# A change to a kernel

A Trainium2 kernel in raw Bass. Each change is traced through the code before it is run; then its result is given, and at the end why.

## The inputs

From the reference program:

~~~python
kernel_name = 'mk_adaln_ffn_d2_seqx_r8_7a10b1'
~~~

The reference program's inputs, by name, type and shape:

~~~text
x: float32 [128, 32, 128]
cond_8: float32 [128, 8]
L0_cond_W_base: float32 [128, 128]
L0_cond_b_base: float32 [128]
L0_cond_As: float32 [8, 16, 128]
L0_cond_Bs: float32 [8, 128, 16]
L0_ffn_weight: float32 [128, 128]
L0_ffn_gamma: float32 [128]
L0_ffn_beta: float32 [128]
L1_cond_skill_gate: float32 [8, 128, 512]
L1_cond_skill_up: float32 [8, 128, 512]
L1_cond_skill_down: float32 [8, 512, 128]
L1_cond_shared_gate: float32 [128, 512]
L1_cond_shared_up: float32 [128, 512]
L1_cond_shared_down: float32 [512, 128]
L1_ffn_w_gate: float32 [384, 128]
L1_ffn_w_up: float32 [384, 128]
L1_ffn_w_down: float32 [128, 384]
~~~

## The kernel

This version passes the check below. Parts that the changes do not touch are left out, as marked.

~~~python
from contextlib import ExitStack
import concourse.bass as bass
from concourse import mybir
F32 = mybir.dt.float32
F32R = mybir.dt.float32r
BF16 = mybir.dt.bfloat16
I32 = mybir.dt.int32
I16 = mybir.dt.int16
U16 = mybir.dt.uint16
U32 = mybir.dt.uint32
ALU = mybir.AluOpType
ACT = mybir.ActivationFunctionType
X = mybir.AxisListType.X
ADD, SUB, MUL = ALU.add, ALU.subtract, ALU.mult
RMAX = bass.bass_isa.ReduceOp.max
T = 32
E = 8
NT = 70
NSLOT = 288
CH = 18
RM = 12582912.0
EARLY = 3
class Queue:
    def __init__(self, sem):
        self.sem, self.n, self.items = sem, 0, []
    def do(self, fn, *waits, sig=True):
        self.n += bool(sig)
        self.items.append((waits, fn, self.sem if sig else None, 1))
        return (self.sem, self.n)
    def dma(self, fn, sem, count, *waits):
        self.items.append((waits, fn, sem, 16))
        return (sem, 16 * count)
    def wait(self, *waits):
        self.items.append((waits, None, None, 0))
    def emit(self, eng):
        seen = {}
        for waits, fn, sem, by in self.items:
            for s, v in waits:
                if v > seen.get(s.name, 0):
                    eng.wait_ge(s, v)
                    seen[s.name] = v
            if fn is not None:
                ins = fn(eng)
                if sem is not None:
                    ins.then_inc(sem, by)
def program(nc, x, cond, Wb, bb, As, Bs, fw, gamma, beta, sg, su, sd, hg, hu, hd, wg, wu, wd, out):
    ctx = ExitStack()
    with ctx:
        base = 16512
        off = [base]
        def at(name, shape, dt, o=None):
            n = 2 if dt in (BF16, I16, U16) else 4
            for d in shape[1:]:
                n *= d
            n = (n + 31) // 32 * 32
            if o is None:
                o = off[0]
                off[0] += n
            assert o + n <= 229344, (name, o + n)
            return nc.alloc_sbuf_tensor_at(name, shape, dt, offset=o)
        def sem(name):
            return ctx.enter_context(nc.semaphore(name))
        ps = ctx.enter_context(nc.psum_tensor("ps", [128, 4096], F32))
        bank = [ps[:, 512 * i:512 * i + 512] for i in range(8)]
        X1h = at("X1h", [128, T, 128], F32R)
        X1l = at("X1l", [128, T, 128], F32R)
        identF = at("identF", [128, 128], F32)
        identR = at("identR", [128, 128], F32R)
        WQ = at("WQ", [128, 9, 128], F32)
        Pm = at("Pm", [128, NSLOT], F32R)
        S = at("S", [128, 192], F32)
# ... lines 72 to 77 left out
        WD = at("WD", [128, 2, E * 512], F32R)
        RB = off[0]
        xin = at("xin", [128, T, 128], F32)
        xnT = at("xnT", [128, T * 128], F32)
        xTh = at("xTh", [128, 3, 512], F32R)
        xTl = at("xTl", [128, 3, 512], F32R)
        hs = at("hs", [128, 512], F32)
        hTh = at("hTh", [128, 2, 512], F32R)
        hTl = at("hTl", [128, 2, 512], F32R)
        xn = at("xn", [128, 2, 512], F32)
        zs = at("zs", [128, 512], F32)
        stg = at("stg", [128, 4, 512], F32)
        WbTh = at("WbTh", [128, 128], F32R)
        WbTl = at("WbTl", [128, 128], F32R)
        AsTh = at("AsTh", [128, 128], F32R)
        AsTl = at("AsTl", [128, 128], F32R)
        BTh = at("BTh", [128, 128], F32R)
        BTl = at("BTl", [128, 128], F32R)
        w2T = at("w2T", [128, 128], F32)
        tern = at("tern", [128, 128], BF16)
        qT = at("qT", [128, T * 128], BF16, RB + 32768)
        o = RB + 16384
        wbr = at("wbr", [128, 128], F32, o)
        asr = at("asr", [128, 128], F32, o + 512)
        bsr = at("bsr", [128, 128], F32, o + 1024)
        w2r = at("w2r", [128, 128], F32, o + 1536)
        o += 8192
        fwr = at("fwr", [128, 128], F32, o)
        tneg = at("tneg", [128, 128], F32, o + 512)
        tpos = at("tpos", [128, 128], F32, o + 1024)
        tsc = at("tsc", [128, 128], F32, o + 1536)
        ones = at("ones", [128, 128], F32, o + 2048)
        tri = at("tri", [128, 128], F32, o + 2560)
        iof = at("iof", [128, NSLOT], F32, o + 3072)
        tmpP = at("tmpP", [128, NSLOT], F32, o + 4224)
        ioi = at("ioi", [128, NSLOT], I32, o + 5376)
        etF = at("etF", [1, 72], F32, o + 6528)
        ST = at("ST", [128, 2, 52], F32, o + 7168)
        o = RB
        XW = CH * 128
        xg = [[at("xgh0", [128, XW], F32R, o + 40960), at("xgh1", [128, XW], F32R, o)],
              [at("xgl0", [128, XW], F32R, o + 50176), at("xgl1", [128, XW], F32R, o + 9216)]]
        Hb = at("Hb", [128, 2, 512], F32, o + 18432)
        HTh = at("HTh", [128, 2, 512], F32R, o + 22528)
        HTl = at("HTl", [128, 2, 512], F32R, o + 26624)
# ... lines 123 to 127 left out
        SD = at("SD", [128, 2, 512], F32R, o + 67584)
        C = at("C", [128, T, 128], F32, R1)
        G0 = at("G0", [128, T, 128], F32, R1 + 16384)
# ... lines 131 to 136 left out
        U = at("U", [128, 3, 4096], F32, R1 + 49152)
        G = at("G", [128, 3, 4096], F32, RB)
# ... lines 139 to 147 left out
        UF = at("UF", [128, 6, 1024], F32, R1 + 73728)
# ... lines 149 to 151 left out
        yscr = nc.dram_tensor("yscr", (4 * NT, 4096), F32, kind="Internal").ap()
        pe, act, dve, pool, sp = (Queue(sem(n)) for n in ("s_pe", "s_act", "s_dve", "s_pool", "s_sp"))
        def tr(o_, i_, id_):
            return lambda e: e.transpose(o_, i_, id_)
        def mm(o_, l, r, start, stop):
            return lambda e: e.matmul(o_, l, r, start=start, stop=stop, skip_group_check=True)
        def cp(o_, i_):
            return lambda e: e.tensor_copy(o_, i_)
        def acp(o_, i_, func=ACT.Copy, **kw):
            return lambda e: e.activation(o_, i_, func, **kw)
        def tt(o_, a, b, op):
            return lambda e: e.tensor_tensor(o_, a, b, op)
        def ts(o_, a, s1, s2, op0, op1=ALU.bypass):
            return lambda e: e.tensor_scalar(o_, a, s1, s2, op0, op1)
        def stt(o_, a, s, b, op0, op1):
            return lambda e: e.scalar_tensor_tensor(out=o_, in0=a, scalar=s, in1=b, op0=op0, op1=op1)
        def red(o_, i_, op, absv=False):
            return lambda e: e.tensor_reduce(o_, i_, X, op, apply_absolute_value=absv)
        def split(src, hi, lo, *waits, free=()):
            a = act.do(acp(hi, src), *waits, *free)
            return a, dve.do(tt(lo, src, hi.bitcast(F32), SUB), a, *waits, *free)
        s_in = [sem(f"s_in{i}") for i in range(8)]
        s_stg = [sem(f"s_stg{i}") for i in range(4)]
        l_x, l_stg, stg_free = [], {}, {}
        def load_w(n):
            e_, m, b = n // 3, n % 3, n % 4
            src = (sg, su, sd)[m][e_]
            dst = stg[:, b, :]
            if m == 2:
                src, dst = src.rearrange("(c p) h -> p c h", p=128), dst.rearrange("p (c h) -> p c h", c=4)
            l_stg[n] = sp.dma(lambda e: e.dma_start(dst, src), s_stg[b], n // 4 + 1, *opt(stg_free, n - 4))
        def opt(d, k):
            return (d[k],) if k in d else ()
        l_cond = act.dma(lambda e: e.dma_start(S[:, 0:8], cond), s_in[0], 1)
        act.dma(lambda e: e.dma_start(asr[:, :], As.rearrange("e r c -> (e r) c")), s_in[1], 1)
        act.dma(lambda e: e.dma_start(bsr[:, :].rearrange("o (e r) -> o e r", e=E), Bs.rearrange("e o r -> o e r")), s_in[1], 2)
        l_w0 = act.dma(lambda e: e.dma_start(wbr[:, :], Wb), s_in[1], 3)
        def load_x(j):
            k = sem(f"s_x{j}")
            l_x.append(sp.dma(lambda e, j=j: e.dma_start(xin[:, 8 * j:8 * j + 8, :], x[:, 8 * j:8 * j + 8, :]), k, 1))
# ... lines 192 to 199 left out
        l_fw = sp.dma(lambda e: e.dma_start(S[:, 9:10], beta.rearrange("(n a) -> n a", a=1)), s_in[2], 4)
# ... lines 201 to 206 left out
        k0 = pool.do(lambda e: e.memset(tri[:, :], 1.0))
        k_id = pool.do(lambda e: e.affine_select(out=identF[:, :], in_=identF[:, :], compare_op=ALU.not_equal, fill=1.0,
                                                 base=0, pattern=[[-1, 128]], channel_multiplier=1), k0)
        k_tri = pool.do(lambda e: e.affine_select(out=tri[:, :], in_=tri[:, :], compare_op=ALU.is_gt, fill=0.0,
                                                  base=0, pattern=[[1, 128]], channel_multiplier=-1), k0)
        nw = 0
        def split_w(count):
            nonlocal nw
            for n in range(nw, min(nw + count, 3 * E)):
                e_, m, b = n // 3, n % 3, n % 4
                ws = slice(512 * e_, 512 * e_ + 512)
                hi, lo = ((WMh[m][:, ws], WMl[m][:, ws]) if m < 2 else (WD[:, 0, ws], WD[:, 1, ws]))
                if n % 3 == 2 and n > 4:
                    a = pool.do(ts(hi, stg[:, b, :], 1.0, 0.0, MUL, ADD), l_stg[n])
                else:
                    a = act.do(acp(hi, stg[:, b, :]), l_stg[n])
                stg_free[n] = pool.do(tt(lo, stg[:, b, :], hi.bitcast(F32), SUB), a)
                if n + 4 < 3 * E:
                    load_w(n + 4)
                nw = n + 1
        tok = {}
# ... lines 228 to 284 left out
            tok["P"] = dve.do(stt(Pm[:, :], iof[:, :], S[:, 43:44], tmpP[:, :], ALU.is_equal, ADD), (dve.sem, dve.n))
# ... lines 286 to 313 left out
        routing = route()
        def fill(k=1):
            for _ in range(k):
                next(routing, None)
        d_rm = dve.do(lambda e: e.memset(S4[:, 36:37], RM))
        RMC = S4[:, 36:37]
        fill(1)
        split_w(1)
        pe.do(tr(bank[7][:, 0:128], wbr[:, :], identF[:, :]), l_w0, k_id, sig=False)
        pe.do(tr(bank[7][:, 128:256], asr[:, :], identF[:, :]), sig=False)
        p_ = pe.do(tr(bank[7][:, 256:384], bsr[:, :], identF[:, :]))
        d_ws, a_ws = None, {}
        small = ((WbTh, WbTl), (AsTh, AsTl), (BTh, BTl))
        for i, (h_, l_) in enumerate(small):
            a_ws[i] = act.do(acp(h_[:, :], bank[7][:, 128 * i:128 * i + 128]), p_)
        fill(1)
        for i, (h_, l_) in enumerate(small):
            d_ws = dve.do(tt(l_[:, :], bank[7][:, 128 * i:128 * i + 128], h_[:, :].bitcast(F32), SUB), a_ws[2])
        A0, A1, AZ, A2, A3 = (bank[0], bank[1]), bank[2], bank[3], (bank[4], bank[7]), bank[5]
        a_xh, d_xl, d_hs, a_hh, k_hl, p_h, p_z = {}, {}, {}, {}, {}, {}, {}
        a_zs, p_n, d_st, a_xn, p_s, a_x3, d_red = {}, {}, {}, {}, {}, {}, {}
        def root(v, a):
            d_ = dve.do(lambda e: e.reciprocal(v[:, 36:40], v[:, 44:48]), a)
            yield
            d_ = dve.do(tt(v[:, 28:32], v[:, 36:40], v[:, 36:40], MUL), d_)
            yield
            d_ = dve.do(tt(v[:, 28:32], v[:, 28:32], v[:, 40:44], MUL), d_)
            yield
            d_ = dve.do(ts(v[:, 28:32], v[:, 28:32], -0.5, 1.5, MUL, ADD), d_)
            yield
            d_ = dve.do(tt(v[:, 44:48], v[:, 28:32], v[:, 36:40], MUL), d_)
            yield
            tok["st"] = dve.do(stt(v[:, 48:52], v[:, 24:28], -0.5, v[:, 44:48], MUL, MUL), d_)
        none = iter(())
        for n in range(13):
            if n < 8:
                for t in range(4):
                    p_ = pe.do(tr(A0[n % 2][:, 128 * t:128 * t + 128], xin[:, 4 * n + t, :], identF[:, :]),
                               l_x[n // 2], k_id, *opt(d_xl, n - 2), sig=(t == 3))
                a_xh[n] = act.do(acp(xTh[:, n % 3, :], A0[n % 2]), p_, *opt(p_z, n - 3))
            rt = none
            if 0 <= n - 4 < 8:
                v = ST[:, n % 2, :]
                a = act.do(acp(v[:, 44:48], v[:, 40:44], ACT.Sqrt), d_st[n - 4])
                rt = root(v, a)
            j = n - 1
            if 0 <= j < 8:
                pe.do(mm(A1, AsTh[:, :], xTh[:, j % 3, :], True, False), a_xh[j], d_ws, a_ws[1], *opt(d_hs, j - 1), sig=False)
                pe.do(mm(A1, AsTl[:, :], xTh[:, j % 3, :], False, False), sig=False)
                p_h[j] = pe.do(mm(A1, AsTh[:, :], xTl[:, j % 3, :], False, True), d_xl[j])
            j = n - 3
            if 0 <= j < 8:
                a_zs[j] = act.do(acp(zs[:, :], AZ, ACT.Identity, bias=S[:, 143:144]), p_z[j], l_fw, *opt(p_n, j - 1))
                Z = A2[j % 2]
                for t in range(4):
                    p_n[j] = pe.do(tr(Z[:, 128 * t:128 * t + 128], zs[:, 128 * t:128 * t + 128], identF[:, :]),
                                   a_zs[j], *opt(a_xn, j - 2), sig=(t == 3))
            next(rt, None)
            j = n - 1
            if 0 <= j < 8:
                d_hs[j] = dve.do(tt(hs[:, :].rearrange("p (t b) -> p t b", t=4), A1.rearrange("p (t b) -> p t b", t=4),
                                    w2T[:, :].rearrange("p (a b) -> p a b", a=1).broadcast_to([128, 4, 128]), MUL),
                                 p_h[j], tok["w2"], *opt(k_hl, j - 1))
                a_hh[j] = act.do(acp(hTh[:, j % 2, :], hs[:, :]), d_hs[j], *opt(p_z, j - 2))
                k_hl[j] = pool.do(tt(hTl[:, j % 2, :], hs[:, :], hTh[:, j % 2, :].bitcast(F32), SUB), a_hh[j])
            if n < 8:
                d_xl[n] = dve.do(tt(xTl[:, n % 3, :], A0[n % 2], xTh[:, n % 3, :].bitcast(F32), SUB), a_xh[n], *opt(p_z, n - 3))
            split_w((0, 0, 1, 1, 1, 1, 1, 1, 1, 1, 2, 2, 0)[n])
            next(rt, None)
            j = n - 3
            if 0 <= j < 8:
                Z, v = A2[j % 2], ST[:, j % 2, :]
                w = v[:, 0:24].rearrange("p (t k) -> p k t", k=6)
                for t in range(4):
                    dve.do(lambda e, t=t, v=v, Z=Z: e.bn_stats(v[:, 6 * t:6 * t + 6], Z[:, 128 * t:128 * t + 128]),
                           p_n[j], *opt(a_xn, j - 2))
                    last = (dve.sem, dve.n)
                    next(rt, None)
                fill(1)
                d0 = dve.do(tt(v[:, 28:32], w[:, 1, :], w[:, 4, :], SUB), last)
                d1 = dve.do(tt(v[:, 32:36], w[:, 2, :], w[:, 5, :], ADD))
                dve.do(tt(v[:, 24:28], w[:, 1, :], w[:, 4, :], ADD))
                d0 = dve.do(tt(v[:, 28:32], v[:, 28:32], v[:, 28:32], MUL), d0)
            for _ in rt:
                fill(1)
            j = n - 5
            if 0 <= j < 8:
                for t in range(4):
                    p_s[j] = pe.do(tr(A3[:, 128 * t:128 * t + 128], xn[:, j % 2, 128 * t:128 * t + 128], identF[:, :]),
                                   a_xn[j], *opt(a_x3, j - 1), sig=(t == 3))
                late = (tok["P"], tok["et"], tok["alpha"]) if j >= 4 else ()
                a_x3[j] = act.do(acp(xnT[:, 512 * j:512 * j + 512], A3, ACT.Identity, scale=S[:, 8:9], bias=S[:, 9:10]),
                                 p_s[j], l_fw, *late, d_ws)
            j = n - 2
            if 0 <= j < 8:
                b = j % 3
                pe.do(mm(AZ, WbTh[:, :], xTh[:, b, :], True, False), *opt(a_zs, j - 1), sig=False)
                pe.do(mm(AZ, WbTl[:, :], xTh[:, b, :], False, False), sig=False)
                pe.do(mm(AZ, WbTh[:, :], xTl[:, b, :], False, False), sig=False)
                pe.do(mm(AZ, BTh[:, :], hTh[:, j % 2, :], False, False), a_hh[j], sig=False)
                pe.do(mm(AZ, BTl[:, :], hTh[:, j % 2, :], False, False), sig=False)
                p_z[j] = pe.do(mm(AZ, BTh[:, :], hTl[:, j % 2, :], False, True), k_hl[j])
            j = n - 5
            if 0 <= j - 1 < 8:
                d_red[j - 1] = dve.do(red(S[:, 183 + j:184 + j], xnT[:, 512 * j - 512:512 * j], ALU.max, True), a_x3[j - 1])
            fill(2)
            j = n - 3
            if 0 <= j < 8:
                d0 = dve.do(stt(v[:, 36:40], v[:, 32:36], 1.0 / 32, v[:, 28:32], MUL, ADD), d0, d1)
            fill(1)
            if 0 <= j < 8:
                d_st[j] = dve.do(ts(v[:, 40:44], v[:, 36:40], 0.25, 1e-5, MUL, ADD), d0)
            fill(2)
            j = n - 4
            if 0 <= j < 8:
                Z, v = A2[j % 2], ST[:, j % 2, :]
                for t in range(4):
                    a_xn[j] = act.do(acp(xn[:, j % 2, 128 * t:128 * t + 128], Z[:, 128 * t:128 * t + 128], ACT.Identity,
                                         scale=v[:, 44 + t:45 + t], bias=v[:, 48 + t:49 + t]), tok["st"], *opt(p_s, j - 2))
            split_w((1, 1, 1, 1, 1, 1, 1, 1, 1, 1, 1, 0, 0)[n])
            if n == 4:
                sp.dma(lambda e: e.dma_start(WQ[:, 0:3, :], wu.rearrange("(k p) h -> p k h", p=128)), s_in[3], 1)
                sp.dma(lambda e: e.dma_start(WQ[:, 3:6, :], wg.rearrange("(k p) h -> p k h", p=128)), s_in[3], 2)
                l_r9 = sp.dma(lambda e: e.dma_start(WQ[:, 6:9, :], wd.rearrange("p (k i) -> p k i", k=3)), s_in[3], 3)
        fill(100)
        d_red[7] = dve.do(red(S[:, 191:192], xnT[:, 3584:4096], ALU.max, True), a_x3[7])
        act.do(acp(S[:, 11:12], S[:, 13:14], ACT.Gelu_apprx_tanh))
        k_wm = (pool.sem, pool.n)
        a_wm = (act.sem, act.n)
        d_w01, d_sidx, d_P, d_et, d_idR = tok["w01"], tok["sidx"], tok["P"], tok["et"], tok["idR"]
        d_ = dve.do(red(S[:, 180:181], S[:, 184:192], ALU.max), d_red[7])
        def allmax(src, dst, d_):
            return pool.do(lambda e: e.partition_all_reduce(dst, src, 128, RMAX), d_)
        k_ = allmax(S[:, 180:181], S[:, 181:182], d_)
        d_ = dve.do(ts(S[:, 182:183], S[:, 181:182], 1e-8, 1.0 / 127, ALU.max, MUL), k_)
        dve.do(lambda e: e.reciprocal(S[:, 183:184], S[:, 182:183]), d_)
        d_sa = dve.do(tt(S[:, 180:181], S[:, 182:183], S[:, 142:143], MUL), d_)
# ... lines 451 to 455 left out
        def quant(j):
            c = slice(512 * j, 512 * j + 512)
            a_q[j] = act.do(acp(xnT[:, c], xnT[:, c], ACT.Identity, scale=S[:, 183:184], bias=RMC), d_sa, d_rm)
            d_qt[j] = dve.do(ts(qT[:, c], xnT[:, c], RM, None, SUB), a_q[j], *lastA)
        def product(j):
            c = slice(512 * j, 512 * j + 512)
            for t in range(4):
                p_ = pe.do(mm(bank[j % 4][:, 128 * t:128 * t + 128], qT[:, c][:, 128 * t:128 * t + 128], tern[:, :],
                              True, True), d_qt[j], *opt(d_q, j - 4), sig=(t == 3))
            p_q[j] = p_
        def add_x(j):
            xj = xin[:, 4 * j:4 * j + 4, :].rearrange("p t c -> p (t c)")
            xh = X1h[:, 4 * j:4 * j + 4, :].rearrange("p t c -> p (t c)")
            xl = X1l[:, 4 * j:4 * j + 4, :].rearrange("p t c -> p (t c)")
            d_q[j] = dve.do(stt(xj, bank[j % 4], S[:, 180:181], xj, MUL, ADD), p_q[j])
            x_h[j] = act.do(acp(xh, xj), d_q[j])
            x_l[j] = pool.do(tt(xl, xj, xh.bitcast(F32), SUB), x_h[j])
# ... lines 473 to 486 left out
        def expert_of(i):
            def ld(e):
                reg[i] = e.value_load(etI[0:1, i:i + 1], min_val=0, max_val=7 * 512)
            pe.items.append(((d_et,), ld, None, 0))
# ... lines 491 to 514 left out
        def four_bits():
            Sb = S4[:, 0:36]
            w9 = WQ[:, :, :].rearrange("p k (q i) -> p (k q) i", i=32)
            def wide(c):
                return c.rearrange("p (q a) -> p q a", a=1).broadcast_to([128, 36, 32])
            d_ = dve.do(lambda e: e.tensor_reduce(Sb, w9, X, ALU.max, apply_absolute_value=True), l_r9)
            yield
            d_ = dve.do(ts(Sb, Sb, 1.0 / 7.0, 1e-12, MUL, ALU.max), d_)
            yield
            d_ = dve.do(lambda e: e.reciprocal(S[:, 104:140], Sb), d_)
            yield
            d_ = dve.do(tt(w9, w9, wide(S[:, 104:140]), MUL), d_)
            yield
            d_ = dve.do(ts(WQ[:, :, :], WQ[:, :, :], RM, RM, ADD, SUB), d_)
            yield
            tok["wq"] = dve.do(tt(w9, w9, wide(Sb), MUL), d_)
        BG, BU, BT, BY, BX = (bank[0], bank[1]), (bank[2], bank[3]), (bank[4], bank[5]), bank[6], bank[7]
        fG, fU, fT, fY, fX = [(), ()], [(), ()], [(), ()], (), ()
        fxg = [(), ()]
        bits = four_bits()
        fH, fHT, fYb = [(), ()], [(), ()], [(), (), (), ()]
        first = tuple(part1)
        units = {("m", c): [(p, t0, min(7, T - t0)) for t0 in range(0, T, 7) for p in range(2)] for c in range(1, 4)}
# ... lines 538 to 557 left out
        d_h, s_ht = {}, {}
# ... lines 559 to 576 left out
        def turn(i):
            b = i % 2
            for q in range(4):
                p_ = pe.do(tr(BT[b][:, 128 * q:128 * q + 128], Hb[:, b, 128 * q:128 * q + 128], identF[:, :]),
                           d_h[i], *fT[b], sig=(q == 3))
            fH[b] = (p_,)
            a = act.do(acp(HTh[:, b, :], BT[b]), p_, *fHT[b])
            s_ht[i] = dve.do(tt(HTl[:, b, :], BT[b], HTh[:, b, :].bitcast(F32), SUB), a)
            fT[b] = (s_ht[i],)
        s_y = [sem(f"s_y{k}") for k in range(4)]
        y_tok = [None] * 4
        def down(i):
# ... lines 589 to 649 left out
        h_lo, d_y, k_g, d_k = {}, {}, {}, {}
        d_c = []
        def shared_hidden(n):
            d_hb[n] = dve.do(tt(HbS[:, n % 4, :], Gb[:, n % 2, :], BU[n % 2], MUL), p_up[n], a_up[n], *opt(h_lo, n - 4), *moe_done)
            fU[n % 2] = (d_hb[n],)
        def shared_split(n):
            j, q = n // 4, n % 4
            a = act.do(acp(HSh[:, j % 2, q, :], HbS[:, n % 4, :]), d_hb[n], *fHS[j % 2], *moe_done)
            h_lo[n] = (dve if n < 5 or n > 29 else pool).do(tt(HSl[:, j % 2, q, :], HbS[:, n % 4, :], HSh[:, j % 2, q, :].bitcast(F32), SUB), a)
        def flat(A, j, a=0, b=4):
            return A[:, 4 * j + a:4 * j + b, :].rearrange("p t c -> p (t c)")
        def weigh(j):
            k_g[j] = pool.do(ts(flat(G0, j), flat(G0, j), S[:, 38:39], 0.0, MUL, ADD), l_g, d_w01)
            d_k[j] = dve.do(stt(flat(G0, j), flat(G1, j), S[:, 39:40], flat(G0, j), MUL, ADD), k_g[j])
        def shared_down(m):
            j, q = m // 4, m % 4
            B, ws = (BY, BT[0])[j % 2], slice(128 * (m % 4), 128 * (m % 4) + 128)
            hi, lo = HSh[:, j % 2, q, :], HSl[:, j % 2, q, :]
            pe.do(mm(B, SD[:, 0, ws], hi, q == 0, False), h_lo[m], *fYS[j % 2], sig=False)
            pe.do(mm(B, SD[:, 1, ws], hi, False, False), sig=False)
            p_ = pe.do(mm(B, SD[:, 0, ws], lo, False, q == 3), sig=(q == 3))
            if q == 3:
                fHS[j % 2] = (p_,)
                if j < EARLY:
                    d_y[j] = act.do(acp(flat(C, j), B), p_)
                else:
                    d_y[j] = dve.do(tt(flat(C, j), B, flat(C, j), ADD), p_, a_k[j])
                fYS[j % 2] = (d_y[j],)
        def turn_k(j):
            nonlocal fK
            for t in range(4):
                p_ = pe.do(tr(BT[1][:, 128 * t:128 * t + 128], G0[:, 4 * j + t, :], identF[:, :]), d_k[j], *fK, sig=(t == 3))
            if j < EARLY:
                d_y[j] = dve.do(tt(flat(C, j), BT[1], flat(C, j), ADD), p_, d_y[j])
                fK = (d_y[j],)
            else:
                a_k[j] = act.do(acp(flat(C, j), BT[1]), p_)
                fK = (a_k[j],)
        def largest_c(j):
            d_c.append(dve.do(red(S[:, 184 + j:185 + j], flat(C, j), ALU.max, True), d_y[j]))
        fK, a_k = moe_done, {}
        fYS = [(*fY, moe_done[1]), (*fY, moe_done[1])]
        def turn_wf(g_):
            nonlocal d_wf
            for q in range(3):
                p_ = pe.do(tr(BX[:, 128 * q:128 * q + 128], WQ[:, 3 * g_ + q, :], identF[:, :]), *fX, *opt(a_wf, g_ - 1),
                           *((d_wf,) if d_wf else ()), tok["wq"], *opt(d_hb, 15), sig=(q == 2))
            if g_ < 2:
                h_ = WFh[:, 3 * g_:3 * g_ + 3, :].rearrange("p k c -> p (k c)")
                l_ = WFl[:, 3 * g_:3 * g_ + 3, :].rearrange("p k c -> p (k c)")
            else:
                h_, l_ = WFd[:, :, 0, :], WFd[:, :, 1, :]
            src = BX[:, 0:384] if g_ < 2 else BX[:, 0:384].rearrange("p (k c) -> p k c", k=3)
            a_wf[g_], d_wf = split(src, h_, l_, p_)
# ... lines 704 to 728 left out
        MX, SX, IX, SU, IU, SG_, IG, SGQ, S2, I2, S3, I3, _, _, _, SXQ, SGR = range(48, 65)
        def col(k):
            return S[:, k:k + 1]
        d_ = dve.do(red(S[:, 60:61], S[:, 184:192], ALU.max), *d_c)
        k_ = allmax(S[:, 60:61], col(MX), d_)
        d_ = dve.do(ts(col(SX), col(MX), 1.0 / 32767, 1e-12, MUL, ALU.max), k_)
# ... lines 735 to 737 left out
        def quant_c(j):
            cs = slice(512 * j, 512 * j + 512)
            a = act.do(acp(C_i[:, cs], flat(C, j), ACT.Identity, scale=col(IX)), d_ix, *end2)
            if j % 2:
                k_ = pool.do(ts(flat(C, j), C_i[:, cs], 1.0, 0.0, MUL, ADD), a)
                a = act.do(acp(XCh[:, cs], C_i[:, cs]), a)
                d_xc[j] = pool.do(tt(XCl[:, cs], flat(C, j), XCh[:, cs].bitcast(F32), SUB), a, k_, *end2)
            else:
                a = pool.do(ts(XCh[:, cs], C_i[:, cs], 1.0, 0.0, MUL, ADD), a, *end2) if j else act.do(acp(XCh[:, cs], C_i[:, cs]), a)
                d_xc[j] = dve.do(tt(XCl[:, cs], C_i[:, cs], XCh[:, cs].bitcast(F32), SUB), a, *end2)
# ... lines 748 to 750 left out
        def up_gate(w_, j):
# ... lines 752 to 754 left out
            for q in range(3):
                k = bi % 8
                B = bank[k]
# ... lines 758 to 765 left out
        def scale_of(w_):
            k1 = 61 + w_
            d_ = dve.do(red(col(k1), S[:, 64 + 24 * w_:88 + 24 * w_], ALU.max), dred[-1])
            k_ = allmax(col(k1), col(MX), d_)
            sc, iv = (SU, IU) if w_ == 0 else (SG_, IG)
            d_ = dve.do(ts(col(sc), col(MX), col(SXQ), 1e-12, MUL, ALU.max), k_, d_sxq)
            d_ = dve.do(lambda e, iv=iv, sc=sc: e.reciprocal(col(iv), col(sc)), d_)
            return dve.do(tt(col(iv), col(iv), col(SX), MUL), d_)
# ... lines 774 to 787 left out
        NP = len(edge) - 1
        def pc(p):
            return slice(edge[p], edge[p + 1])
        def part(A, k, p):
            return A[:, k, 0:edge[p + 1] - edge[p]]
        ON_POOL = (2, 4, 6, 8, 10)
        PIECES = (0, 1, 3, 2, 5, 4, 7, 6, 9, 8, 11, 10, 12, 13)
        THEN = {0: (0,), 1: (1,), 3: (3,), 5: (5, 2), 7: (7, 4), 9: (9, 6), 11: (11, 8), 12: (12,), 13: (10, 13)}
        k_f = {}
        k_u = {}
        def whole_u(p):
            k_u[p] = pool.do(ts(U_i[:, pc(p)], Uf[:, pc(p)], col(IU), 0.0, MUL, ADD), d_su, *opt(k_u, p - 1))
# ... lines 800 to 822 left out
        d_ = dve.do(red(col(61), S[:, 66:66 + NP], ALU.max), g3[NP - 1])
        k_ = allmax(col(61), col(MX), d_)
        d_s2 = dve.do(ts(col(S2), col(MX), col(SGR), 1e-12, MUL, ALU.max), k_, d_sgq)
        d_ = dve.do(lambda e: e.reciprocal(col(I2), col(S2)), d_s2)
# ... lines 827 to 839 left out
        d_ = dve.do(red(col(61), S[:, 66:66 + NP], ALU.max), d_)
        k_x, l_o = {}, {}
        def whole(j):
            xh = X1h[:, 4 * j:4 * j + 4, :].rearrange("p t c -> p (t c)").bitcast(F32)
            xl = X1l[:, 4 * j:4 * j + 4, :].rearrange("p t c -> p (t c)").bitcast(F32)
            k_x[j] = pool.do(tt(ob[:, j % 4, :], xh, xl, ADD), *opt(l_o, j - 4), endu)
# ... lines 846 to 848 left out
        d_ = dve.do(ts(col(S3), col(MX), col(SGR), 1e-12, MUL, ALU.max), k_, d_i3)
        d_ = dve.do(lambda e: e.reciprocal(col(62), col(S3)), d_)
# ... lines 851 to 853 left out
        def quant_o(j):
            cs = slice(512 * j, 512 * j + 512)
            for q in (slice(0, 1), slice(1, 2), slice(2, 3)) if j < 1 else (slice(0, 3),):
                a = act.do(acp(O_i[:, q, cs], G[:, q, cs], ACT.Identity, scale=col(I3)), d_s)
                if j % 2:
                    a = pool.do(ts(Oh[:, q, cs], O_i[:, q, cs], 1.0, 0.0, MUL, ADD), a)
                else:
                    a = act.do(acp(Oh[:, q, cs], O_i[:, q, cs]), a)
                o_[j] = dve.do(tt(Ol[:, q, cs], O_i[:, q, cs], Oh[:, q, cs].bitcast(F32), SUB), a)
        p_o = {}
        def down_o(j):
            for t in range(4):
                c1 = slice(512 * j + 128 * t, 512 * j + 128 * t + 128)
                z = ps[:, 1024 * (j % 4) + 256 * t:1024 * (j % 4) + 256 * t + 256]
                for q in range(3):
                    pe.do(mm(z.rearrange("p (a n) -> p a n", a=2), Oh[:, q, c1], WFd[:, q, :, :], q == 0, False),
                          o_[j], *opt(d_o, j - 4), sig=False)
                    p_o[j, t] = pe.do(mm(z[:, 0:128], Ol[:, q, c1], WFd[:, q, 0, :], False, q == 2), sig=(q == 2 and t % 2))
        def add_o(j):
            r = j % 4
            if j >= 2:
                whole(j)
            for t in (0, 2) if j == 7 else (0,):
                w = 2 if j == 7 else 4
                zz = ps[:, 1024 * r + 256 * t:1024 * r + 256 * (t + w)].rearrange("p (t a n) -> p a t n", a=2, n=128)
                o3 = ob[:, r, 128 * t:128 * (t + w)].rearrange("p (t n) -> p t n", n=128)
                d_ = dve.do(stt(o3, zz[:, 0], col(S3), o3, MUL, ADD), p_o[j, t + w - 1], k_x[j])
                d_o[j] = dve.do(stt(o3, zz[:, 1], col(S3), o3, MUL, ADD), d_)
                l_o[j] = sp.dma(lambda e, t=t, w=w, o3=o3: e.dma_start(out[:, 4 * j + t:4 * j + t + w, :], o3),
                                s_ob[r], j // 4 + 1 + (t > 0), d_o[j])
# ... lines 884 to 893 left out
        def _(e):
            sp.emit(e)
        @block.gpsimd
        def _(e):
            pool.emit(e)
        @block.scalar
        def _(e):
            act.emit(e)
        @block.vector
        def _(e):
            dve.emit(e)
        @block.tensor
        def _(e):
            pe.emit(e)
_INS = ['x', 'cond_8', 'L0_cond_W_base', 'L0_cond_b_base', 'L0_cond_As', 'L0_cond_Bs', 'L0_ffn_weight', 'L0_ffn_gamma',
        'L0_ffn_beta', 'L1_cond_skill_gate', 'L1_cond_skill_up', 'L1_cond_skill_down', 'L1_cond_shared_gate',
        'L1_cond_shared_up', 'L1_cond_shared_down', 'L1_ffn_w_gate', 'L1_ffn_w_up', 'L1_ffn_w_down']
def kernel(**inputs):
# ... lines 912 to 917 left out
    for name in _INS:
        a = _np.ascontiguousarray(inputs[name])
        arrays[f"in_{name}_dram"] = a
        args.append(nc.dram_tensor(f"in_{name}_dram", a.shape, _mybir.dt.from_np(a.dtype), kind="ExternalInput").ap())
    args.append(nc.dram_tensor("out_0_dram", (128, 32, 128), _mybir.dt.float32, kind="ExternalOutput").ap())
# ... lines 923 to 926 left out
~~~

## The check

Each version is built for the chip and then run in the instruction-level simulator with its race detector on. The run must end, and the outputs must be finite and agree with the reference within bounds. A version can fail by a data race, a semaphore race, a deadlock, NaN or inf, wrong values, a read of memory that it has not written, or a refusal by the build. The simulator fills memory that was never written with NaN and refuses most reads of bytes that still belong to an earlier tile.

## Change 1, to the kernel above

~~~diff
--- before.py
+++ after.py
@@ -81,38 +81,34 @@
         xnT = at("xnT", [128, T * 128], F32)
         xTh = at("xTh", [128, 3, 512], F32R)
         xTl = at("xTl", [128, 3, 512], F32R)
-        hs = at("hs", [128, 512], F32)
-        hTh = at("hTh", [128, 2, 512], F32R)
-        hTl = at("hTl", [128, 2, 512], F32R)
-        xn = at("xn", [128, 2, 512], F32)
-        zs = at("zs", [128, 512], F32)
+        hs = at("hs", [128, 2, 512], F32)
+        sq = at("sq", [128, 2, 512], F32)
+        wbr = at("wbr", [128, 128], F32)
+        asr = at("asr", [128, 128], F32)
+        bsr = at("bsr", [128, 128], F32)
+        w2r = at("w2r", [128, 128], F32)
+        fwr = at("fwr", [128, 128], F32)
+        tneg = at("tneg", [128, 128], F32)
+        tpos = at("tpos", [128, 128], F32)
+        tsc = at("tsc", [128, 128], F32)
+        ones = at("ones", [128, 128], F32)
+        tri = at("tri", [128, 128], F32)
+        ctr = at("ctr", [128, 128], F32)
+        iof = at("iof", [128, NSLOT], F32)
+        tmpP = at("tmpP", [128, NSLOT], F32)
+        ioi = at("ioi", [128, NSLOT], I32, RB + 30720)
+        etF = at("etF", [1, 72], F32)
+        ST = at("ST", [128, 2, 8], F32)
+        KC = at("KC", [128, 8], F32)
         stg = at("stg", [128, 4, 512], F32)
         WbTh = at("WbTh", [128, 128], F32R)
         WbTl = at("WbTl", [128, 128], F32R)
         AsTh = at("AsTh", [128, 128], F32R)
         AsTl = at("AsTl", [128, 128], F32R)
-        BTh = at("BTh", [128, 128], F32R)
-        BTl = at("BTl", [128, 128], F32R)
+        BT = at("BT", [128, 128], F32)
         w2T = at("w2T", [128, 128], F32)
         tern = at("tern", [128, 128], BF16)
         qT = at("qT", [128, T * 128], BF16, RB + 32768)
-        o = RB + 16384
-        wbr = at("wbr", [128, 128], F32, o)
-        asr = at("asr", [128, 128], F32, o + 512)
-        bsr = at("bsr", [128, 128], F32, o + 1024)
-        w2r = at("w2r", [128, 128], F32, o + 1536)
-        o += 8192
-        fwr = at("fwr", [128, 128], F32, o)
-        tneg = at("tneg", [128, 128], F32, o + 512)
-        tpos = at("tpos", [128, 128], F32, o + 1024)
-        tsc = at("tsc", [128, 128], F32, o + 1536)
-        ones = at("ones", [128, 128], F32, o + 2048)
-        tri = at("tri", [128, 128], F32, o + 2560)
-        iof = at("iof", [128, NSLOT], F32, o + 3072)
-        tmpP = at("tmpP", [128, NSLOT], F32, o + 4224)
-        ioi = at("ioi", [128, NSLOT], I32, o + 5376)
-        etF = at("etF", [1, 72], F32, o + 6528)
-        ST = at("ST", [128, 2, 52], F32, o + 7168)
         o = RB
         XW = CH * 128
         xg = [[at("xgh0", [128, XW], F32R, o + 40960), at("xgh1", [128, XW], F32R, o)],
@@ -209,6 +205,9 @@
                                                  base=0, pattern=[[-1, 128]], channel_multiplier=1), k0)
         k_tri = pool.do(lambda e: e.affine_select(out=tri[:, :], in_=tri[:, :], compare_op=ALU.is_gt, fill=0.0,
                                                   base=0, pattern=[[1, 128]], channel_multiplier=-1), k0)
+        k_ctr = pool.do(ts(ctr[:, :], identF[:, :], 1.0, -1.0 / 128, MUL, ADD), k_id)
+        k_kc = pool.do(lambda e: e.memset(KC[:, 0:4], -0.5))
+        k_kd = pool.do(lambda e: e.memset(KC[:, 4:5], 1.0 / 128))
         nw = 0
         def split_w(count):
             nonlocal nw
@@ -216,10 +215,7 @@
                 e_, m, b = n // 3, n % 3, n % 4
                 ws = slice(512 * e_, 512 * e_ + 512)
                 hi, lo = ((WMh[m][:, ws], WMl[m][:, ws]) if m < 2 else (WD[:, 0, ws], WD[:, 1, ws]))
-                if n % 3 == 2 and n > 4:
-                    a = pool.do(ts(hi, stg[:, b, :], 1.0, 0.0, MUL, ADD), l_stg[n])
-                else:
-                    a = act.do(acp(hi, stg[:, b, :]), l_stg[n])
+                a = act.do(acp(hi, stg[:, b, :]), l_stg[n])
                 stg_free[n] = pool.do(tt(lo, stg[:, b, :], hi.bitcast(F32), SUB), a)
                 if n + 4 < 3 * E:
                     load_w(n + 4)
@@ -318,130 +314,87 @@
         d_rm = dve.do(lambda e: e.memset(S4[:, 36:37], RM))
         RMC = S4[:, 36:37]
         fill(1)
-        split_w(1)
-        pe.do(tr(bank[7][:, 0:128], wbr[:, :], identF[:, :]), l_w0, k_id, sig=False)
-        pe.do(tr(bank[7][:, 128:256], asr[:, :], identF[:, :]), sig=False)
-        p_ = pe.do(tr(bank[7][:, 256:384], bsr[:, :], identF[:, :]))
-        d_ws, a_ws = None, {}
-        small = ((WbTh, WbTl), (AsTh, AsTl), (BTh, BTl))
-        for i, (h_, l_) in enumerate(small):
+        pe.do(mm(bank[7][:, 0:128], wbr[:, :], ctr[:, :], True, True), l_w0, k_ctr, sig=False)
+        pe.do(mm(bank[7][:, 256:384], bsr[:, :], ctr[:, :], True, True), sig=False)
+        pe.do(mm(bank[7][:, 384:385], ctr[:, :], S[:, 143:144], True, True), l_fw, sig=False)
+        p_ = pe.do(tr(bank[7][:, 128:256], asr[:, :], identF[:, :]), k_id)
+        a_ws = {}
+        for i, h_ in ((1, AsTh), (0, WbTh)):
             a_ws[i] = act.do(acp(h_[:, :], bank[7][:, 128 * i:128 * i + 128]), p_)
-        fill(1)
-        for i, (h_, l_) in enumerate(small):
-            d_ws = dve.do(tt(l_[:, :], bank[7][:, 128 * i:128 * i + 128], h_[:, :].bitcast(F32), SUB), a_ws[2])
-        A0, A1, AZ, A2, A3 = (bank[0], bank[1]), bank[2], bank[3], (bank[4], bank[7]), bank[5]
-        a_xh, d_xl, d_hs, a_hh, k_hl, p_h, p_z = {}, {}, {}, {}, {}, {}, {}
-        a_zs, p_n, d_st, a_xn, p_s, a_x3, d_red = {}, {}, {}, {}, {}, {}, {}
-        def root(v, a):
-            d_ = dve.do(lambda e: e.reciprocal(v[:, 36:40], v[:, 44:48]), a)
-            yield
-            d_ = dve.do(tt(v[:, 28:32], v[:, 36:40], v[:, 36:40], MUL), d_)
-            yield
-            d_ = dve.do(tt(v[:, 28:32], v[:, 28:32], v[:, 40:44], MUL), d_)
-            yield
-            d_ = dve.do(ts(v[:, 28:32], v[:, 28:32], -0.5, 1.5, MUL, ADD), d_)
-            yield
-            d_ = dve.do(tt(v[:, 44:48], v[:, 28:32], v[:, 36:40], MUL), d_)
-            yield
-            tok["st"] = dve.do(stt(v[:, 48:52], v[:, 24:28], -0.5, v[:, 44:48], MUL, MUL), d_)
-        none = iter(())
-        for n in range(13):
-            if n < 8:
+        a_bt = act.do(acp(BT[:, :], bank[7][:, 256:384]), p_)
+        a_bc = act.do(acp(KC[:, 5:6], bank[7][:, 384:385]), p_)
+        for i, h_, l_ in ((1, AsTh, AsTl), (0, WbTh, WbTl)):
+            d_ws = dve.do(tt(l_[:, :], bank[7][:, 128 * i:128 * i + 128], h_[:, :].bitcast(F32), SUB), a_bc)
+        d_gb = dve.do(tt(KC[:, 6:7], KC[:, 5:6], S[:, 8:9], MUL), a_bc, l_fw)
+        A0, A1, AZ, AV, AR = (bank[0], bank[1]), bank[2], bank[3], bank[4], (bank[5], bank[7])
+        a_xh, d_xl, d_hs, p_h, p_z, p_v, p_r = {}, {}, {}, {}, {}, {}, {}
+        a_sq, a_zg, d_v, k_rs, d_xn, a_be, d_red = {}, {}, {}, {}, {}, {}, {}
+        def cols(j):
+            return slice(512 * j, 512 * j + 512)
+        FILLS = (9, 7, 5, 4, 4, 4, 4, 4, 4, 4, 4)
+        SPLITS = (1, 2, 2, 2, 3, 3, 3, 3, 2, 2, 1)
+        for n in range(12):
+            i = n
+            if i < 8:
                 for t in range(4):
-                    p_ = pe.do(tr(A0[n % 2][:, 128 * t:128 * t + 128], xin[:, 4 * n + t, :], identF[:, :]),
-                               l_x[n // 2], k_id, *opt(d_xl, n - 2), sig=(t == 3))
-                a_xh[n] = act.do(acp(xTh[:, n % 3, :], A0[n % 2]), p_, *opt(p_z, n - 3))
-            rt = none
-            if 0 <= n - 4 < 8:
-                v = ST[:, n % 2, :]
-                a = act.do(acp(v[:, 44:48], v[:, 40:44], ACT.Sqrt), d_st[n - 4])
-                rt = root(v, a)
-            j = n - 1
-            if 0 <= j < 8:
-                pe.do(mm(A1, AsTh[:, :], xTh[:, j % 3, :], True, False), a_xh[j], d_ws, a_ws[1], *opt(d_hs, j - 1), sig=False)
-                pe.do(mm(A1, AsTl[:, :], xTh[:, j % 3, :], False, False), sig=False)
-                p_h[j] = pe.do(mm(A1, AsTh[:, :], xTl[:, j % 3, :], False, True), d_xl[j])
-            j = n - 3
-            if 0 <= j < 8:
-                a_zs[j] = act.do(acp(zs[:, :], AZ, ACT.Identity, bias=S[:, 143:144]), p_z[j], l_fw, *opt(p_n, j - 1))
-                Z = A2[j % 2]
+                    p_ = pe.do(tr(A0[i % 2][:, 128 * t:128 * t + 128], xin[:, 4 * i + t, :], identF[:, :]),
+                               l_x[i // 2], k_id, *opt(d_xl, i - 2), sig=(t == 3))
+                a_xh[i] = act.do(acp(xTh[:, i % 3, :], A0[i % 2]), p_, *opt(p_z, i - 3))
+                d_xl[i] = dve.do(tt(xTl[:, i % 3, :], A0[i % 2], xTh[:, i % 3, :].bitcast(F32), SUB), a_xh[i], *opt(p_z, i - 3))
+            i = n - 4
+            if 0 <= i < 8:
+                a_be[i] = act.do(acp(xnT[:, cols(i)], xnT[:, cols(i)], ACT.Identity, bias=S[:, 9:10]), d_xn[i])
+            i = n - 2
+            if 0 <= i < 8:
+                b = i % 3
+                pe.do(mm(AZ, WbTh[:, :], xTh[:, b, :], True, False), a_ws[0], *opt(a_zg, i - 1), sig=False)
+                pe.do(mm(AZ, WbTl[:, :], xTh[:, b, :], False, False), d_ws, sig=False)
+                pe.do(mm(AZ, WbTh[:, :], xTl[:, b, :], False, False), sig=False)
+                p_z[i] = pe.do(mm(AZ, BT[:, :], hs[:, i % 2, :], False, True), a_bt, d_hs[i])
+                a_sq[i] = act.do(acp(sq[:, i % 2, :], AZ, ACT.Square, bias=KC[:, 5:6]), p_z[i], *opt(p_v, i - 2))
+                a_zg[i] = act.do(acp(xnT[:, cols(i)], AZ, ACT.Identity, scale=S[:, 8:9], bias=KC[:, 6:7]), p_z[i], d_gb)
+            fill(2)
+            i = n - 1
+            if 0 <= i < 8:
+                b = i % 3
+                pe.do(mm(A1, AsTh[:, :], xTh[:, b, :], True, False), a_xh[i], d_ws, *opt(d_hs, i - 1), sig=False)
+                pe.do(mm(A1, AsTl[:, :], xTh[:, b, :], False, False), sig=False)
+                p_h[i] = pe.do(mm(A1, AsTh[:, :], xTl[:, b, :], False, True), d_xl[i])
+                d_hs[i] = dve.do(tt(hs[:, i % 2, :].rearrange("p (t b) -> p t b", t=4), A1.rearrange("p (t b) -> p t b", t=4),
+                                    w2T[:, :].rearrange("p (a b) -> p a b", a=1).broadcast_to([128, 4, 128]), MUL),
+                                 p_h[i], tok["w2"], *opt(p_z, i - 2))
+            i = n - 4
+            if 0 <= i < 8:
+                d_red[i] = dve.do(red(S[:, 184 + i:185 + i], xnT[:, cols(i)], ALU.max, True), a_be[i])
+            if n < 11:
+                fill(FILLS[n] // 2)
+            i = n - 2
+            if 0 <= i < 8:
                 for t in range(4):
-                    p_n[j] = pe.do(tr(Z[:, 128 * t:128 * t + 128], zs[:, 128 * t:128 * t + 128], identF[:, :]),
-                                   a_zs[j], *opt(a_xn, j - 2), sig=(t == 3))
-            next(rt, None)
-            j = n - 1
-            if 0 <= j < 8:
-                d_hs[j] = dve.do(tt(hs[:, :].rearrange("p (t b) -> p t b", t=4), A1.rearrange("p (t b) -> p t b", t=4),
-                                    w2T[:, :].rearrange("p (a b) -> p a b", a=1).broadcast_to([128, 4, 128]), MUL),
-                                 p_h[j], tok["w2"], *opt(k_hl, j - 1))
-                a_hh[j] = act.do(acp(hTh[:, j % 2, :], hs[:, :]), d_hs[j], *opt(p_z, j - 2))
-                k_hl[j] = pool.do(tt(hTl[:, j % 2, :], hs[:, :], hTh[:, j % 2, :].bitcast(F32), SUB), a_hh[j])
-            if n < 8:
-                d_xl[n] = dve.do(tt(xTl[:, n % 3, :], A0[n % 2], xTh[:, n % 3, :].bitcast(F32), SUB), a_xh[n], *opt(p_z, n - 3))
-            split_w((0, 0, 1, 1, 1, 1, 1, 1, 1, 1, 2, 2, 0)[n])
-            next(rt, None)
-            j = n - 3
-            if 0 <= j < 8:
-                Z, v = A2[j % 2], ST[:, j % 2, :]
-                w = v[:, 0:24].rearrange("p (t k) -> p k t", k=6)
+                    p_v[i] = pe.do(mm(AV[:, t:t + 1], sq[:, i % 2, 128 * t:128 * t + 128], KC[:, 4:5], True, True),
+                                   a_sq[i], k_kd, *opt(d_v, i - 1), sig=(t == 3))
+                d_v[i] = dve.do(ts(ST[:, i % 2, 0:4], AV[:, 0:4], 1.0, 1e-5, MUL, ADD), p_v[i], *opt(k_rs, i - 2))
+                k_rs[i] = pool.do(tt(ST[:, i % 2, 4:8], ST[:, i % 2, 0:4], KC[:, 0:4], ALU.pow), d_v[i], k_kc, *opt(p_r, i - 2))
+            i = n - 3
+            if 0 <= i < 8:
+                B = AR[i % 2]
                 for t in range(4):
-                    dve.do(lambda e, t=t, v=v, Z=Z: e.bn_stats(v[:, 6 * t:6 * t + 6], Z[:, 128 * t:128 * t + 128]),
-                           p_n[j], *opt(a_xn, j - 2))
-                    last = (dve.sem, dve.n)
-                    next(rt, None)
-                fill(1)
-                d0 = dve.do(tt(v[:, 28:32], w[:, 1, :], w[:, 4, :], SUB), last)
-                d1 = dve.do(tt(v[:, 32:36], w[:, 2, :], w[:, 5, :], ADD))
-                dve.do(tt(v[:, 24:28], w[:, 1, :], w[:, 4, :], ADD))
-                d0 = dve.do(tt(v[:, 28:32], v[:, 28:32], v[:, 28:32], MUL), d0)
-            for _ in rt:
-                fill(1)
-            j = n - 5
-            if 0 <= j < 8:
-                for t in range(4):
-                    p_s[j] = pe.do(tr(A3[:, 128 * t:128 * t + 128], xn[:, j % 2, 128 * t:128 * t + 128], identF[:, :]),
-                                   a_xn[j], *opt(a_x3, j - 1), sig=(t == 3))
-                late = (tok["P"], tok["et"], tok["alpha"]) if j >= 4 else ()
-                a_x3[j] = act.do(acp(xnT[:, 512 * j:512 * j + 512], A3, ACT.Identity, scale=S[:, 8:9], bias=S[:, 9:10]),
-                                 p_s[j], l_fw, *late, d_ws)
-            j = n - 2
-            if 0 <= j < 8:
-                b = j % 3
-                pe.do(mm(AZ, WbTh[:, :], xTh[:, b, :], True, False), *opt(a_zs, j - 1), sig=False)
-                pe.do(mm(AZ, WbTl[:, :], xTh[:, b, :], False, False), sig=False)
-                pe.do(mm(AZ, WbTh[:, :], xTl[:, b, :], False, False), sig=False)
-                pe.do(mm(AZ, BTh[:, :], hTh[:, j % 2, :], False, False), a_hh[j], sig=False)
-                pe.do(mm(AZ, BTl[:, :], hTh[:, j % 2, :], False, False), sig=False)
-                p_z[j] = pe.do(mm(AZ, BTh[:, :], hTl[:, j % 2, :], False, True), k_hl[j])
-            j = n - 5
-            if 0 <= j - 1 < 8:
-                d_red[j - 1] = dve.do(red(S[:, 183 + j:184 + j], xnT[:, 512 * j - 512:512 * j], ALU.max, True), a_x3[j - 1])
-            fill(2)
-            j = n - 3
-            if 0 <= j < 8:
-                d0 = dve.do(stt(v[:, 36:40], v[:, 32:36], 1.0 / 32, v[:, 28:32], MUL, ADD), d0, d1)
-            fill(1)
-            if 0 <= j < 8:
-                d_st[j] = dve.do(ts(v[:, 40:44], v[:, 36:40], 0.25, 1e-5, MUL, ADD), d0)
-            fill(2)
-            j = n - 4
-            if 0 <= j < 8:
-                Z, v = A2[j % 2], ST[:, j % 2, :]
-                for t in range(4):
-                    a_xn[j] = act.do(acp(xn[:, j % 2, 128 * t:128 * t + 128], Z[:, 128 * t:128 * t + 128], ACT.Identity,
-                                         scale=v[:, 44 + t:45 + t], bias=v[:, 48 + t:49 + t]), tok["st"], *opt(p_s, j - 2))
-            split_w((1, 1, 1, 1, 1, 1, 1, 1, 1, 1, 1, 0, 0)[n])
+                    p_r[i] = pe.do(mm(B[:, 128 * t:128 * t + 128], ST[:, i % 2, 4 + t:5 + t].broadcast_to([128, 128]),
+                                      identF[:, :], True, True), k_rs[i], a_bc, d_ws, *opt(d_xn, i - 2), sig=(t == 3))
+                d_xn[i] = dve.do(tt(xnT[:, cols(i)], B, xnT[:, cols(i)], MUL), p_r[i], a_zg[i])
+            if n < 11:
+                split_w(SPLITS[n])
+                fill(FILLS[n] - FILLS[n] // 2)
             if n == 4:
                 sp.dma(lambda e: e.dma_start(WQ[:, 0:3, :], wu.rearrange("(k p) h -> p k h", p=128)), s_in[3], 1)
                 sp.dma(lambda e: e.dma_start(WQ[:, 3:6, :], wg.rearrange("(k p) h -> p k h", p=128)), s_in[3], 2)
                 l_r9 = sp.dma(lambda e: e.dma_start(WQ[:, 6:9, :], wd.rearrange("p (k i) -> p k i", k=3)), s_in[3], 3)
         fill(100)
-        d_red[7] = dve.do(red(S[:, 191:192], xnT[:, 3584:4096], ALU.max, True), a_x3[7])
         act.do(acp(S[:, 11:12], S[:, 13:14], ACT.Gelu_apprx_tanh))
         k_wm = (pool.sem, pool.n)
         a_wm = (act.sem, act.n)
         d_w01, d_sidx, d_P, d_et, d_idR = tok["w01"], tok["sidx"], tok["P"], tok["et"], tok["idR"]
-        d_ = dve.do(red(S[:, 180:181], S[:, 184:192], ALU.max), d_red[7])
+        d_ = dve.do(red(S[:, 180:181], S[:, 184:192], ALU.max), *d_red.values())
         def allmax(src, dst, d_):
             return pool.do(lambda e: e.partition_all_reduce(dst, src, 128, RMAX), d_)
         k_ = allmax(S[:, 180:181], S[:, 181:182], d_)
@@ -528,7 +481,7 @@
             d_ = dve.do(ts(WQ[:, :, :], WQ[:, :, :], RM, RM, ADD, SUB), d_)
             yield
             tok["wq"] = dve.do(tt(w9, w9, wide(Sb), MUL), d_)
-        BG, BU, BT, BY, BX = (bank[0], bank[1]), (bank[2], bank[3]), (bank[4], bank[5]), bank[6], bank[7]
+        BG, BU, BH, BY, BX = (bank[0], bank[1]), (bank[2], bank[3]), (bank[4], bank[5]), bank[6], bank[7]
         fG, fU, fT, fY, fX = [(), ()], [(), ()], [(), ()], (), ()
         fxg = [(), ()]
         bits = four_bits()
@@ -577,11 +530,11 @@
         def turn(i):
             b = i % 2
             for q in range(4):
-                p_ = pe.do(tr(BT[b][:, 128 * q:128 * q + 128], Hb[:, b, 128 * q:128 * q + 128], identF[:, :]),
+                p_ = pe.do(tr(BH[b][:, 128 * q:128 * q + 128], Hb[:, b, 128 * q:128 * q + 128], identF[:, :]),
                            d_h[i], *fT[b], sig=(q == 3))
             fH[b] = (p_,)
-            a = act.do(acp(HTh[:, b, :], BT[b]), p_, *fHT[b])
-            s_ht[i] = dve.do(tt(HTl[:, b, :], BT[b], HTh[:, b, :].bitcast(F32), SUB), a)
+            a = act.do(acp(HTh[:, b, :], BH[b]), p_, *fHT[b])
+            s_ht[i] = dve.do(tt(HTl[:, b, :], BH[b], HTh[:, b, :].bitcast(F32), SUB), a)
             fT[b] = (s_ht[i],)
         s_y = [sem(f"s_y{k}") for k in range(4)]
         y_tok = [None] * 4
@@ -663,7 +616,7 @@
             d_k[j] = dve.do(stt(flat(G0, j), flat(G1, j), S[:, 39:40], flat(G0, j), MUL, ADD), k_g[j])
         def shared_down(m):
             j, q = m // 4, m % 4
-            B, ws = (BY, BT[0])[j % 2], slice(128 * (m % 4), 128 * (m % 4) + 128)
+            B, ws = (BY, BH[0])[j % 2], slice(128 * (m % 4), 128 * (m % 4) + 128)
             hi, lo = HSh[:, j % 2, q, :], HSl[:, j % 2, q, :]
             pe.do(mm(B, SD[:, 0, ws], hi, q == 0, False), h_lo[m], *fYS[j % 2], sig=False)
             pe.do(mm(B, SD[:, 1, ws], hi, False, False), sig=False)
@@ -678,12 +631,12 @@
         def turn_k(j):
             nonlocal fK
             for t in range(4):
-                p_ = pe.do(tr(BT[1][:, 128 * t:128 * t + 128], G0[:, 4 * j + t, :], identF[:, :]), d_k[j], *fK, sig=(t == 3))
+                p_ = pe.do(tr(BH[1][:, 128 * t:128 * t + 128], G0[:, 4 * j + t, :], identF[:, :]), d_k[j], *fK, sig=(t == 3))
             if j < EARLY:
-                d_y[j] = dve.do(tt(flat(C, j), BT[1], flat(C, j), ADD), p_, d_y[j])
+                d_y[j] = dve.do(tt(flat(C, j), BH[1], flat(C, j), ADD), p_, d_y[j])
                 fK = (d_y[j],)
             else:
-                a_k[j] = act.do(acp(flat(C, j), BT[1]), p_)
+                a_k[j] = act.do(acp(flat(C, j), BH[1]), p_)
                 fK = (a_k[j],)
         def largest_c(j):
             d_c.append(dve.do(red(S[:, 184 + j:185 + j], flat(C, j), ALU.max, True), d_y[j]))
~~~

### Trace

1. The hunks in order.
 - Allocation: `hs` doubles. `sq`, `ctr`, `KC` and a small `ST` appear. `wbr` through `etF` leave the overlay on `xnT` for their own bytes. `ioi` goes to RB+30720. `hTh`, `hTl`, `xn`, `zs`, `BTh`, `BTl` go, and `BT` is F32.
 - Pool prologue: writes `ctr` and `KC[:, 0:5]`.
 - `split_w`: every high half is now made on ACT.
 - Prelude and loop: centred weights through bank 7; banks 0 to 5 and 7; 12 trips in place of 13; `xnT` is filled channel-major.
 - After the loop: the final max waits on all of `d_red`.
 - The PSUM pair `BT` becomes `BH` in `turn`, `shared_down`, `turn_k`.

2. Space from RB. Old: 32768 + 12288 + 2048 + 4096·3 + 2048 + 8192 + 3072 + 768 = 73472. New: 32768 + 12288 + 8192 (`hs`, `sq`) + 11·512 = 5632 + 2304 + 288 + 64 + 32 + 8192 + 2048 + 1280 = 73088. The running end falls by 384 bytes.

3. Does `ioi` at RB+30720 collide with `xnT`? `xnT` spans RB+16384 to RB+32768, so `ioi` covers columns 3584 to 3871, which is group 7. The first loop write there is `a_zg[7]` at n = 9, waiting on `p_z[7]`, which waits on `d_hs[7]` from DVE at n = 8. By that emission `fill` has been asked for 1 + 57 + 2 = 60 route steps. The line that reads `ioi` is left out; any DVE read emitted before `d_hs[7]` is covered by its counter. The other scratch tiles no longer touch `xnT`, so dropping `late` loses nothing for them.

4. Algebra of the prelude. `mm(bank[7][:, 0:128], wbr, ctr)` gives sum over o of `wbr[o,c]·ctr[o,o']`, with `ctr` = I − 1/128. That is the transposed base weight, centred over the output channel. `bsr` and the bias `S[:, 143:144]` get the same. The normalised mean is therefore zero, and `a_sq` squares AZ + `KC[:, 5]`. `a_zg` writes (AZ + bias)·gamma through `scale=S[:, 8:9]`, `bias=KC[:, 6:7]`. `d_xn` multiplies by rstd and `a_be` adds beta. This matches the old LayerNorm.

5. Variance and broadcast. `AV[:, t]` = sum over channels of `sq[k, token]`/128, one value per token partition. `d_v` adds 1e-5, and `k_rs` raises to −0.5 on Pool, SBUF to SBUF, so the rule in the Trainium skill's PSUM page that GpSimd cannot touch PSUM is kept. The skill does not say whether Pool takes `ALU.pow`; this remains a small build risk. `p_r` uses `ST[:, ., 4+t]` broadcast as stationary against `identF`: out[m,n] = rs[n]. A zero column step in the stationary needs no other partition, and the operand is F32 on both sides.

6. First-read checks on `KC`. Columns 0:4 are covered by `k_kc`, column 4 by `k_kd`, column 6 by `d_gb`. Is column 5 safe for `a_sq[0]`, written and read on ACT? `a_sq` waits only on `p_z[0]`, whose listed `a_bt` precedes `a_bc`. But the second matmul of that group waits `d_ws`, and `d_ws` waits `a_bc`. So `a_bc` is complete. `S[:, 9:10]` for `a_be`: `d_gb` waits `l_fw`, and ACT waited on `d_gb` in `a_zg` before. The PE read of `S[:, 143]` waits `l_fw` directly.

7. Bank 7. PE writes columns 0:385 and the last write carries `p_`. ACT copies follow `p_`; DVE subtractions wait `a_bc`, the last ACT read. The next PE write is `p_r[1]` at n = 4, which lists `a_bc` and `d_ws`. `d_ws` is the last of two DVE increments, so both reads are done. No two engines meet in that bank.

8. Loop by hand. n = 0: transposes 0, `a_xh[0]`, `d_xl[0]`. n = 1: `p_h[0]`, `d_hs[0]`. n = 2: `p_z[0]`, `a_sq[0]`, `a_zg[0]`, `p_v[0]`, `d_v[0]`, `k_rs[0]`. n = 3: `p_r[0]`, `d_xn[0]`. n = 4: `a_be[0]`, `d_red[0]`. Last: `p_z[7]` at n = 9, `d_xn[7]` at n = 10, `a_be[7]` at n = 11. Twelve trips finish all eight groups.

9. Do the `opt` lookups exist when used? Take n = 6. `a_xh[6]` needs `p_z[3]` (emitted n = 5). `d_hs[5]` needs `p_z[3]` (n = 5). `a_sq[4]` needs `p_v[2]` (n = 4). `k_rs[4]` needs `p_r[2]` (n = 5). `d_v[4]` needs `k_rs[2]` (n = 4). `p_r[3]` needs `d_xn[1]` (n = 4). `p_z[4]` needs `a_zg[3]` (n = 5), which follows `a_sq[3]` on ACT. None is silently empty.

10. Banks in the loop. Bank 0/1: PE waits `d_xl[i-2]`, which waited `a_xh`. Bank 2: `d_hs[i-1]`. Bank 3: ACT alone reads, with PE waiting. Bank 4: `p_v` waits `d_v[i-1]`. Banks 5/7: `d_xn[i-2]`. Every DVE instruction takes only one PSUM input. Each `AV` column and each `B` slice is a single start-and-stop matmul, so the zero-region clearing described in the skill's PSUM page destroys no open sum. AZ has one open group; its F32R and F32 members share it alone.

11. Python-time names and deadlock. `tok["w2"]` is read at n = 1 after 1 + 11 + 2 = 14 route steps; the old code read it after 7, so it exists. `SPLITS` sums to 1+2+2+2+3+3+3+3+2+2+1 = 24 = 3·E, although the lone `split_w(1)` went. Every printed token is made before it is waited on, so emission order itself is a valid execution order, with no cycle among the printed lines. `stg_free` still follows the ACT read through `a`.

12. After the loop. `qT` lies over `xTh` and the start of `xTl`. `d_qt` follows `a_q`, which follows `d_sa`; that chain reaches `d_red[7]`, `a_be[7]`, `d_xn[7]`, `p_r[7]`, which comes after `p_z[7]` on PE, and the skill's TensorE page has matmuls completing in order. `xgl0` (RB+50176 to 59392) now covers most of `sq`, `wbr` to `ctr` and the start of `iof`. The gather lines are left out, but a gather reading `X1h` stands behind `add_x` and so behind the same chain. `lastA` and the body of `down` are left out, as is any use there of the renamed `BT`.

13. Forecast. The riskiest new access is `a_sq[0]` reading `KC[:, 5:6]`; `d_ws` inside the `p_z` group closes it. The `ioi` overlay is next, ordered through `d_hs[7]` for early DVE reads. Residual risks are `ALU.pow` on Pool, then unseen readers of moved scratch. The printed lines show no fault, so a pass is expected.

Verdict before the run: it passes the check (chance of passing: 77 in 100).

### Result

The version passed the check. It also gave the right result on a Trainium2 chip.

## Why change 1 passed

A near version failed with a data race:

~~~text
RaceCondition: Single-core race (core 0)
READ(S_55) without proper synchronization with prior op WRITE(S_55) which is DVE instruction #43, but this READ is only synchronized with DVE instructions through #39.
Prior Instruction I-1754 : DVE TensorTensor wait:S[s_dve]>=41 out=[dt.float32@S_55_set+56:[[192, 128], [1, 8]]] in=[dt.float32@S_55_set+56:[[192, 128], [1, 8]], dt.float32@S_55_set+96:[[192, 128], [1, 8]]] op=AluOpType.mult  update:S[s_dve]++1
[cut]
~~~

From that version to this one:

~~~diff
--- before.py
+++ after.py
@@ -323,8 +323,8 @@
             a_ws[i] = act.do(acp(h_[:, :], bank[7][:, 128 * i:128 * i + 128]), p_)
         a_bt = act.do(acp(BT[:, :], bank[7][:, 256:384]), p_)
-        a_bc = act.do(acp(S[:, 62:63], bank[7][:, 384:385]), p_)
+        a_bc = act.do(acp(KC[:, 5:6], bank[7][:, 384:385]), p_)
         for i, h_, l_ in ((1, AsTh, AsTl), (0, WbTh, WbTl)):
             d_ws = dve.do(tt(l_[:, :], bank[7][:, 128 * i:128 * i + 128], h_[:, :].bitcast(F32), SUB), a_bc)
-        d_gb = dve.do(tt(S[:, 63:64], S[:, 62:63], S[:, 8:9], MUL), a_bc, l_fw)
+        d_gb = dve.do(tt(KC[:, 6:7], KC[:, 5:6], S[:, 8:9], MUL), a_bc, l_fw)
         A0, A1, AZ, AV, AR = (bank[0], bank[1]), bank[2], bank[3], bank[4], (bank[5], bank[7])
         a_xh, d_xl, d_hs, p_h, p_z, p_v, p_r = {}, {}, {}, {}, {}, {}, {}
@@ -352,6 +352,6 @@
                 pe.do(mm(AZ, WbTh[:, :], xTl[:, b, :], False, False), sig=False)
                 p_z[i] = pe.do(mm(AZ, BT[:, :], hs[:, i % 2, :], False, True), a_bt, d_hs[i])
-                a_sq[i] = act.do(acp(sq[:, i % 2, :], AZ, ACT.Square, bias=S[:, 62:63]), p_z[i], *opt(p_v, i - 2))
-                a_zg[i] = act.do(acp(xnT[:, cols(i)], AZ, ACT.Identity, scale=S[:, 8:9], bias=S[:, 63:64]), p_z[i], d_gb)
+                a_sq[i] = act.do(acp(sq[:, i % 2, :], AZ, ACT.Square, bias=KC[:, 5:6]), p_z[i], *opt(p_v, i - 2))
+                a_zg[i] = act.do(acp(xnT[:, cols(i)], AZ, ACT.Identity, scale=S[:, 8:9], bias=KC[:, 6:7]), p_z[i], d_gb)
             fill(2)
             i = n - 1
~~~

Most easily broken is the lifetime of the folded bias and of bias times gamma. `a_sq` and `a_zg` read them on ACT for all eight groups while `fill` interleaves routing work on DVE.

`KC = at("KC", [128, 8], F32)` gives them bytes of their own. The printed writers are the memsets of columns 0:4 and 4:5, `a_bc` for column 5 and `d_gb` for column 6; none overwrites another. First reads are ordered: the second matmul of the `p_z` group waits `d_ws`, which waits `a_bc`, and `a_zg` waits `d_gb`.

The near version kept both in `S[:, 62:63]` and `S[:, 63:64]`. Its message shows a DVE multiply, instruction #43, writing `S_55_set+56` over 8 columns, that is 56 to 63, so both constants lie inside. The reader was synchronised with DVE only through #39. The cut message does not name it; likely it is the `a_sq` or `a_zg` bias read. The multiply is likely routing scratch, whose lines are left out. Ordering that pair alone would leave a value overwritten (not run).

The deciding rule comes from the message and the code: a value read through the whole loop needs columns that interleaved work does not write.

The trace in hindsight. The forecast was right. Step 6 decided most of it: it finds the writer of each `KC` column and closes `a_sq[0]` through `d_ws`. It asks whether each column's own writer is ordered before the first read, but not who else might write the same columns, which is what broke the near version; the private tile answers that too.

Recounted and right: 73472 and 73088 bytes, 60 and 14 route steps asked of `fill`, 24 splits, `ioi` over columns 3584 to 3871.

The pass settles the doubt of steps 5 and 13 over `ALU.pow` on Pool, and the chip run agrees. Steps 3 and 12 rested partly on left-out readers of `ioi` and gather lines; the check found no race there.

To carry over. When a change parks a long-lived constant in columns of a shared scratch tile, check every later writer of those columns, including interleaved work on another engine, besides the order of the first read.
